# A change to a kernel

A Trainium2 kernel in raw Bass. Each change is traced through the code before it is run; then its result is given, and at the end why.

## The inputs

From the reference program:

~~~python
kernel_name = 'mk_gnn_preln_d2_gnn_r8_32da44'
~~~

The reference program's inputs, by name, type and shape:

~~~text
x: float32 [6250, 64]
src: int32 [200000]
dst: int32 [200000]
edge_attr_64: float32 [200000, 64]
L0_gnn_W: float32 [64, 64]
L0_gnn_b: float32 [64]
L1_gnn_msg_W1: float32 [192, 64]
L1_gnn_msg_b1: float32 [64]
L1_gnn_msg_W2: float32 [64, 64]
L1_gnn_msg_b2: float32 [64]
L1_gnn_upd_W1: float32 [128, 64]
L1_gnn_upd_b1: float32 [64]
L1_gnn_upd_W2: float32 [64, 64]
L1_gnn_upd_b2: float32 [64]
~~~

## The kernel

This version passes the check below. Parts that the changes do not touch are left out, as marked.

~~~python
import concourse.bass as bass
from concourse import mybir
from concourse.alu_op_type import AluOpType as ALU
# ... lines 4 to 10 stand in the diff
    E = src.shape[0]
    P = 128
    NB = 50
    NP = NB * P
    NFULL, NREST = N // P, N % P
    T = 8
    SB = T * P
    NSB = -(-E // SB)
    U = 4
    NIT = NSB // U
    assert NSB % U == 0 and NP >= N + 64
    CH = -(-E // (P * P))
    COLS = CH * P
    W = 64
# ... lines 25 to 30 stand in the diff
    b_dram = nc.dram_tensor("b_rows", (NP, D), f32, kind="Internal").ap()
    cnt_dram = nc.dram_tensor("count_by_node", (NB, P), f32, kind="Internal").ap()
    def wide(ap, axis, n):
        shape = list(ap.shape)
        shape[axis] = n
        return ap.broadcast_to(shape)
    ctx = ExitStack()
    with ctx:
        def sb(name, shape, dt=f32):
            return ctx.enter_context(nc.sbuf_tensor(name, shape, dt))
        def sem(name):
            return ctx.enter_context(nc.semaphore(name))
# ... lines 43 to 49 stand in the diff
        b_l0 = sb("b_l0", [P, D])
        w_ab = sb("w_ab", [P, 2 * D])
        b_msg1 = sb("b_msg1", [P, D])
# ... lines 53 to 56 left out
        raw = sb("raw", [P, CH, P], i32)
        rawf = sb("rawf", [P, CH, P])
        srci = sb("srci", [P, COLS], i32)
        dstf = sb("dstf", [P, COLS])
        rel = sb("rel", [P, NSB, T])
        tmp_e = sb("tmp_e", [P, NSB, T])
        base_fast = sb("base_fast", [P, NSB])
        base = sb("base", [P, NSB])
        base_i = sb("base_i", [1, NSB], i32)
        base_pass = sb("base_pass", [P, NSB])
        bad = sb("bad", [P, 1])
        general = sb("general", [P, 1])
        fast = sb("fast", [P, 1])
        passes_i = sb("passes_i", [1, 1], i32)
        X = sb("X", [P, NB, D])
        H = sb("H", [P, NB + 1, D])
        Y = sb("Y", [P, NB, D])
        Z = sb("Z", [P, NB, D])
        hT = sb("hT", [P, NB * P])
# ... lines 76 to 78 left out
        acc = sb("acc", [D + 1, NP])
        s1 = sb("s1", [P, NB])
# ... lines 81 to 84 left out
        cnt = sb("cnt", [P, NB])
        cntT = sb("cntT", [NB, P])
# ... lines 87 to 101 stand in the diff
        s_x = sem("s_x")
        s_wt = sem("s_wt")
        s_tab = sem("s_tab")
        s_v = sem("s_v")
        s_rawf = sem("s_rawf")
        s_tabT = sem("s_tabT")
        s_srci = sem("s_srci")
# ... lines 109 to 112 left out
        s_bad = sem("s_bad")
        s_badp = sem("s_badp")
        s_mode = sem("s_mode")
# ... lines 116 to 121 left out
        s_tr = sem("s_tr")
        s_trc = sem("s_trc")
        s_mm = sem("s_mm")
        s_mmc = sem("s_mmc")
        s_cntT = sem("s_cntT")
        s_cntTc = sem("s_cntTc")
        s_cntd = sem("s_cntd")
        s_cntr = sem("s_cntr")
        s_gd = sem("s_gd")
        s_abd = sem("s_abd")
        s_stT = sem("s_stT")
        s_stc = sem("s_stc")
        s_gelu_in = sem("s_gelu_in")
        s_gelu = sem("s_gelu")
        s_deg = sem("s_deg")
        s_dsq = sem("s_dsq")
# ... lines 138 to 145 stand in the diff
        s_u2c = sem("s_u2c")
        s_u3 = sem("s_u3")
        s_u3c = sem("s_u3c")
        s_aclr = sem("s_aclr")
# ... lines 150 to 164 stand in the diff
        added = sem("added")
        relu_done = sem("relu_done")
        E_ROWS = E // P - (CH - 1) * P
        E_REST = E - (E // P) * P
        src_v, dst_v = (t[0:(CH - 1) * P * P].rearrange("(c q e) -> q c e", q=P, e=P) for t in (src, dst))
# ... lines 170 to 172 left out
        def for_superblocks(eng, step):
            with eng.Fori(0, NIT - 1) as i:
                for k in range(U):
# ... lines 176 to 181 stand in the diff
            sp.wait_ge(s_pad, 1)
            for n, (view, t) in enumerate(((dst_v, dst), (src_v, src))):
                if n:
                    sp.wait_ge(s_rawf, 1)
                sp.dma_start(raw[:, 0:CH - 1, :], view).then_inc(s_raw[n], 16)
                sp.dma_start(raw[0:E_ROWS, CH - 1, :],
                             t[(CH - 1) * P * P:TAIL].rearrange("(q e) -> q e", e=P)).then_inc(s_raw[n], 16)
# ... lines 189 to 205 left out
            sp.dma_start(src_dram, srci[:, :]).then_inc(s_srcd, 16)
            sp.wait_ge(s_srcd, 16)
            sp.wait_ge(s_cntTc, 1)
            sp.dma_start(cnt_dram, cntT[:, :]).then_inc(s_cntd, 16)
            sp.wait_ge(s_cntd, 16)
            sp.wait_ge(s_acc0, 1)
            sp.dma_start(acc[D:D + 1, :], cnt_dram.rearrange("(a b) p -> a (b p)", a=1)).then_inc(s_cntr, 16)
            sp.wait_ge(s_mmc, NB // T + 1)
# ... lines 214 to 224 stand in the diff
            sp.wait_ge(s_abd, 32)
            def load_superblock(r, s, k, tiles, rest):
                sp.wait_ge(summed[1], r * NSB + s + 1)
                if rest is None:
                    for half in range(2):
                        sp.dma_start(eo[:, k, half * 4:half * 4 + 4, 0:D],
                                     edge_x[bass.ds(s * SB + half * 4 * P, 4 * P), :].rearrange("(t p) d -> p t d", p=P)
# ... lines 232 to 236 left out
                b0 = sp.value_load(base_i[0:1, bass.ds(s, 1)], min_val=0, max_val=NP - W)
# ... lines 238 to 254 left out
            sp.dma_start(out[0:NFULL * P, :].rearrange("(b p) d -> p b d", p=P), Y[:, 0:NFULL, :]).then_inc(s_out, 16)
            sp.dma_start(out[NFULL * P:N, :], Y[0:NREST, NFULL, :]).then_inc(s_out, 16)
            sp.wait_ge(s_out, 32)
            sp.wait_ge(s_cntr, 16)
            sp.wait_ge(s_gd, 16)
# ... lines 260 to 266 stand in the diff
            nc.gpsimd.memset(zeros[:, :], 0.0).then_inc(s_const, 1)
            pool.wait_ge(s_const, 1)
            nc.gpsimd.affine_select(out=ident[:, :], in_=ones[:, :], compare_op=ALU.is_equal, fill=0.0, base=0,
                                    pattern=[[-1, P]], channel_multiplier=1).then_inc(s_const, 1)
            nc.gpsimd.affine_select(out=first_row[:, :], in_=ones[:, :], compare_op=ALU.is_equal, fill=0.0, base=0,
# ... lines 272 to 299 stand in the diff
            def link(ins):
                chain[0] += 1
                ins.then_inc(s_v, 1)
                dve.wait_ge(s_v, chain[0])
            V = nc.vector
# ... lines 305 to 313 stand in the diff
            for c in range(0, CH, 4):
                m = min(4, CH - c)
                dve.wait_ge(s_tabT, c // 4 + 1)
                link(V.tensor_copy(dsti[:, c * P:(c + m) * P], psum[:, c // 4, 0:m * P]))
                link(V.tensor_copy(dstf[:, c * P:(c + m) * P], psum[:, c // 4, 0:m * P]))
            V.memset(s1[:, :], 0.0).then_inc(s_dst_ready, 1)
            link(V.tensor_scalar(dsti[:, :], dsti[:, :], 127, None, ALU.bitwise_and))
            link(V.tensor_copy(dlo, dsti[:, 0:NSB * T]))
# ... lines 322 to 327 stand in the diff
                    cols = bass.ds((2 * i + k) * T, T)
                    V.tensor_tensor(one_lo[:, k, :, :], digit[:, :, :],
                                    wide(dlo_b[:, cols].rearrange("p (c t) -> p c t", c=1), 1, P), ALU.is_equal)
# ... lines 331 to 358 stand in the diff
            dve.wait_ge(s_dsq, 1)
# ... lines 360 to 366 stand in the diff
                link(V.tensor_reduce(s1[:, :], X[:, :, :], AX, ALU.add))
                link(V.tensor_scalar(mean[:, :], s1[:, :], 1.0 / D, None, ALU.mult))
                link(V.tensor_tensor(Y[:, :, :], X[:, :, :], bc(mean), ALU.subtract))
                link(V.tensor_tensor(Z[:, :, :], Y[:, :, :], Y[:, :, :], ALU.mult))
                V.tensor_reduce(s2[:, :], Z[:, :, :], AX, ALU.add).then_inc(s_var[n], 1)
                dve.wait_ge(s_std[n], 1)
                link(V.reciprocal(rstd[:, :], std[:, :]))
                V.scalar_tensor_tensor(H[:, 1:NB + 1, :], Y[:, :, :], 0.0, bc(rstd), ALU.max, ALU.mult).then_inc(s_hready[n], 1)
            def edge_pass_setup(r, layer):
# ... lines 376 to 380 left out
                V.tensor_tensor(rel[:, :, :], dst3, base3, ALU.subtract).then_inc(s_pass[layer], 1)
                dve.wait_ge(s_pass[layer], r + 1)
                dve.sem_inc(s_turn[2], 1)
            s_setup = [None]
            def link_r(ins):
                n, r, s, per = s_setup[0]
                s_setup[0] = (n + 1, r, s, per)
# ... lines 388 to 396 stand in the diff
                m = min(4, NB - c)
                dve.wait_ge(s_tr, c // 4 + 1)
                V.tensor_copy(hT[0:D, c * P:(c + m) * P], psum[0:D, (c // 4) % 2, 0:m * P]).then_inc(s_trc, 1)
            for c in range(0, NB, T):
                m = min(T, NB - c)
                dve.wait_ge(s_mm, c // T + 1)
# ... lines 403 to 420 stand in the diff
                        V.tensor_tensor(msg[:, k % 2, :, :], psum[:, 4 + k % 2, :].rearrange("p (t d) -> p t d", d=D),
                                        rows[:, k, :, :], ALU.add).then_inc(added, 1)
                    def add_sums(i, k, b0):
                        n = r * NSB + i * U + k
                        dve.wait_ge(acc_add[layer], n + 2)
                        dve.wait_ge(summed[layer], n + U + 1)
                        V.tensor_tensor(acc[0:D, bass.ds(b0, W)], acc[0:D, bass.ds(b0, W)], psum[0:D, 6 + k % 2, 0:W],
                                        ALU.add).then_inc(acc_add[layer], 1)
                    def step(i, k, last):
                        b0 = dve.value_load(base_i[0:1, bass.ds(i * U + k, 1)], min_val=0, max_val=NP - W)
                        if not last or k + 3 < U:
                            onehots_of(*ahead(i, k, 3))
                        if layer == 1:
                            add_rows(i, k)
                        add_sums(i, k, b0)
                    if layer == 1:
                        dve.wait_ge(counts_reset[1], r + 1)
                        dve.sem_inc(s_turn[2], 1)
                    for k in range(3):
# ... lines 440 to 474 stand in the diff
                q = c // 512
                dve.wait_ge(s_u1, q + 1)
                V.tensor_copy(hT[0:D, c:c + m], psum[0:D, q % 2, 0:m]).then_inc(s_u1c, 1)
            dve.wait_ge(s_u1, NP // 512 + 1)
            V.memset(acc[D:D + 1, :], 1.0).then_inc(s_one_row, 1)
            for c in range(0, NB, T):
                m = min(T, NB - c)
                dve.wait_ge(s_u3, c // T + 1)
                V.tensor_tensor(Y[:, c:c + m, :], psum[:, 4 + (c // T) % 2, 0:m * D].rearrange("p (b d) -> p b d", d=D),
# ... lines 484 to 496 stand in the diff
            passes = act.value_load(passes_i[0:1, 0:1], min_val=1, max_val=PASSES)
            with act.Fori(0, passes) as r:
                def copy_transposed(i, k, older):
                    n = r * NSB + i * U + k
# ... lines 501 to 509 left out
                def step(i, k, last):
                    if not last or k + 2 < U:
                        copy_transposed(*ahead(i, k, 2), True)
                    relu(i, k)
# ... lines 514 to 516 left out
            act.wait_ge(s_wt, 11 * 16)
            for c in range(0, NP, 512):
                m = min(512, NP - c)
                q = c // 512
                act.wait_ge(s_u2, q + 1)
                nc.scalar.activation(acc[0:D, c:c + m], psum[0:D, 2 + q % 2, 0:m], ACT.Relu, bias=b_upd1[:, :]).then_inc(s_u2c, 1)
# ... lines 523 to 529 stand in the diff
                    ins = TT.transpose(psum[:, c // 4, (c % 4) * P:(c % 4 + 1) * P], rawf[:, c, :], ident[:, :])
                    if c % 4 == 3 or c == CH - 1:
# ... lines 532 to 538 stand in the diff
                for k in range(2):
                    pe.wait_ge(s_oh, 2 * i + k + 1)
                    for t in range(T):
# ... lines 542 to 552 stand in the diff
                c = b // 4
                if b % 4 == 0 and c >= 2:
                    pe.wait_ge(s_trc, c - 1)
                ins = TT.transpose(psum[0:D, c % 2, (b % 4) * P:(b % 4 + 1) * P], H[:, b + 1, :], ident[:, :])
                if b % 4 == 3 or b == NB - 1:
                    ins.then_inc(s_tr, 1)
            pe.wait_ge(s_wt, 11 * 16)
            pe.wait_ge(s_trc, (NB + 3) // 4)
            for b in range(NB):
                c = b // T
                if b % T == 0 and c >= 2:
                    pe.wait_ge(s_mmc, c - 1)
                ins = TT.matmul(psum[:, 2 + c % 2, (b % T) * D:(b % T + 1) * D], hT[0:D, b * P:(b + 1) * P], w_l0[:, :],
                                start=True, stop=True)
                if b % T == T - 1 or b == NB - 1:
                    ins.then_inc(s_mm, 1)
# ... lines 569 to 592 stand in the diff
                if b % T == 0 and c >= 2:
                    pe.wait_ge(s_stc, c)
                ins = TT.transpose(psum[:, c % 2, (b % T) * D:(b % T + 1) * D], acc[0:D, b * P:(b + 1) * P], ident[0:D, 0:D])
                if b % T == T - 1 or b == NB - 1:
                    ins.then_inc(s_stT, 1)
            pe.wait_ge(s_hready[1], 1)
            for b in range(NB):
# ... lines 600 to 602 left out
                ins = TT.transpose(psum[:, c % 2, (b % 4) * P:(b % 4 + 1) * P],
# ... lines 604 to 643 left out
                def step(i, k, last):
                    if not last or k + 2 < U:
                        transpose_edges(*ahead(i, k, 2))
                    if not last or k + 1 < U:
                        edge_and_target_terms(*ahead(i, k, 1))
                    sum_messages(i, k)
# ... lines 650 to 695 left out
~~~

## The check

Each version is built for the chip and then run in the instruction-level simulator with its race detector on. The run must end, and the outputs must be finite and agree with the reference within bounds. A version can fail by a data race, a semaphore race, a deadlock, NaN or inf, wrong values, a read of memory that it has not written, or a refusal by the build. The simulator fills memory that was never written with NaN and refuses most reads of bytes that still belong to an earlier tile.

## Change 1, to the kernel above

~~~diff
--- before.py
+++ after.py
@@ -4,7 +4,7 @@
 from contextlib import ExitStack
 def gnn_two_layers(nc: bass.Bass, x, src, dst, edge_x, l0_w, l0_b, msg_w1, msg_b1, msg_w2, msg_b2,
                    upd_w1, upd_b1, upd_w2, upd_b2, out):
-    f32, i32, bf16 = mybir.dt.float32, mybir.dt.int32, mybir.dt.bfloat16
+    f32, i32, bf16, fp16 = mybir.dt.float32, mybir.dt.int32, mybir.dt.bfloat16, mybir.dt.float16
     ACT = mybir.ActivationFunctionType
     AX = mybir.AxisListType.X
     N, D = x.shape
@@ -25,6 +25,18 @@
     PASSES = -(-N // W)
     HI = 50
     LN_EPS = 1e-5
+    SLOTS = 8
+    HS = -(-N // P)
+    KEYS = HS * SLOTS
+    BT = P // SLOTS
+    NPART = 3
+    BW = 2 * W
+    MB, MS = 10, 8
+    NMIX = 7
+    NCB = NMIX * MB
+    S0 = NCB * BT // T
+    assert S0 + NMIX * MS == NSB and MS % U == 0 and MB % 2 == 0
+    ADDS = MB + MS
     src_dram = nc.dram_tensor("src_by_tile", (P, COLS), i32, kind="Internal").ap()
     g_dram = nc.dram_tensor("g_rows", (NP, D), f32, kind="Internal").ap()
     a_dram = nc.dram_tensor("a_rows", (NP, D), f32, kind="Internal").ap()
@@ -43,7 +55,8 @@
         ident = sb("ident", [P, P])
         first_row = sb("first_row", [P, P])
         ones = sb("ones", [P, P])
-        iota_w = sb("iota_w", [P, W])
+        iota_bw = sb("iota_bw", [P, BW])
+        iota_w = iota_bw[:, 0:W]
         digit = sb("digit", [P, P, T], bf16)
         eps_t = sb("eps_t", [P, 1])
         w_l0 = sb("w_l0", [D, D])
@@ -87,15 +100,31 @@
         dis = sb("dis", [P, NB])
         idx = sb("idx", [P, U, T], i32)
         rows = sb("rows", [P, U, T, D])
-        eo = sb("eo", [P, U, T, 2 * D])
+        work = sb("work", [P, (HS + 1) * NPART * D // 2])
+        gtab = work[:, :].bitcast(bf16).rearrange("p (h k d) -> p h k d", k=NPART, d=D)
+        eo = work[:, 0:U * T * 2 * D].rearrange("p (u t d) -> p u t d", u=U, t=T)
         wb = sb("wb", [P, U, D])
         eoT = sb("eoT", [P, 2, T, P])
+        onehot0 = eoT[:, :, :, :].rearrange("p a t e -> p (a t e)").rearrange("p (u t c) -> p u t c", u=U, t=T)
         msg = sb("msg", [P, 2, T, D])
+        counts = hT[:, 0:HS * P].bitcast(bf16).rearrange("p (a h m) -> p a h m", a=2, h=HS)
+        keys = Z[:, :, :].rearrange("p b d -> p (b d)")[:, 0:BT * KEYS // 2].bitcast(fp16).rearrange("p (t k) -> p t k", t=BT)
+        key_digit = sb("key_digit", [P, KEYS], fp16)
+        key_of = raw[:, :, :].rearrange("p c e -> p (c e)")[:, 0:NSB * T].bitcast(f32)
+        raw_flat = rawf[:, :, :].rearrange("p c e -> p (c e)")
+        src_lo_i = raw_flat[:, 0:NSB * T].bitcast(i32)
+        src_lo = raw_flat[:, 0:NSB * T // 2].bitcast(bf16)
+        expand = rows[:, :, :, :].rearrange("p u t d -> p (u t d)")[:, 0:T * P].rearrange("p (q m) -> p q m", m=P)
+        slot_i = sb("slot_i", [P, 1], i32)
+        slot = sb("slot", [P, 1])
+        slot_node = sb("slot_node", [P, CH * T])
+        slot_tmp = sb("slot_tmp", [P, NCB])
+        part = sb("part", [P, 2, D])
+        slot_oh = sb("slot_oh", [P, 2, BW])
         one_lo = sb("one_lo", [P, 2, P, T], bf16)
         one_hi = sb("one_hi", [P, 2, HI, T], bf16)
         zeros = sb("zeros", [P, P], bf16)
         psum = ctx.enter_context(nc.psum_tensor("psum", [P, 8, 512], f32))
-        wT = hT
         s_const = sem("s_const")
         s_pad = sem("s_pad")
         s_raw = [sem("s_raw_dst"), sem("s_raw_src")]
@@ -138,8 +167,8 @@
         s_dis = sem("s_dis")
         s_acc0 = sem("s_acc0")
         s_wc = sem("s_wc")
-        s_pass = [sem("s_pass0"), sem("s_pass1")]
-        s_pdone = [sem("s_pdone0"), sem("s_pdone1")]
+        s_pass = [sem(f"s_pass{l}") for l in range(3)]
+        s_pdone = [sem(f"s_pdone{l}") for l in range(3)]
         s_u1 = sem("s_u1")
         s_u1c = sem("s_u1c")
         s_u2 = sem("s_u2")
@@ -150,15 +179,23 @@
         s_one_row = sem("s_one_row")
         s_turn = [sem("s_turn_pool"), sem("s_turn_sp"), sem("s_turn_dve"), sem("s_turn_pe")]
         s_out = sem("s_out")
-        idx_in = [[sem(f"idx_in{l}_{k}") for k in range(U)] for l in range(2)]
-        gathered = [[sem(f"gathered{l}_{k}") for k in range(U)] for l in range(2)]
-        rows_free = [sem("rows_free0")]
-        onehot = [sem(f"onehot{l}") for l in range(2)]
-        summed = [sem(f"summed{l}") for l in range(2)]
-        acc_add = [sem(f"acc_add{l}") for l in range(2)]
+        idx_in = [[sem(f"idx_in{l}_{k}") for k in range(U)] for l in range(3)]
+        gathered = [[sem(f"gathered{l}_{k}") for k in range(U)] for l in range(3)]
+        onehot = [sem(f"onehot{l}") for l in range(3)]
+        summed = [sem(f"summed{l}") for l in range(3)]
+        acc_add = [sem(f"acc_add{l}") for l in range(3)]
+        key_ready = sem("key_ready")
+        counted = sem("counted")
+        evacuated = sem("evacuated")
+        multiplied = sem("multiplied")
+        part_ready = sem("part_ready")
+        placed = sem("placed")
+        s_gtab = sem("s_gtab")
+        s_tile0 = sem("s_tile0")
+        s_slots = sem("s_slots")
         e_in = [sem(f"e_in{k}") for k in range(U)]
         b_in = [sem(f"b_in{k}") for k in range(U)]
-        counts_reset = [sem(f"counts_reset{l}") for l in range(2)]
+        counts_reset = [sem(f"counts_reset{l}") for l in range(3)]
         transposed = sem("transposed")
         eoT_ready = sem("eoT_ready")
         pre_done = sem("pre_done")
@@ -176,6 +213,16 @@
                     step(i, k, False)
             for k in range(U):
                 step(NIT - 1, k, True)
+        def mixed_bodies(eng, step):
+            for j in range(MB):
+                step(0, j)
+            with eng.Fori(1, NMIX) as i:
+                for j in range(MB):
+                    step(i, j)
+        def place_gathered(k):
+            return 2 + 2 * k
+        def place_counted(j):
+            return j if j < 2 else 2 * j - 1
         block = ctx.enter_context(nc.Block())
         @block.sync
         def _(sp):
@@ -214,11 +261,16 @@
             sp.dma_start(g_dram.rearrange("(b p) d -> p b d", p=P), Y[:, :, :]).then_inc(s_gd, 16)
             sp.wait_ge(s_mode, 1)
             passes = sp.value_load(passes_i[0:1, 0:1], min_val=1, max_val=PASSES)
-            with sp.Fori(0, passes) as r:
-                with sp.Fori(0, NIT) as i:
-                    for k in range(U):
-                        sp.wait_ge(rows_free[0], r * NSB + i * U + k + 1)
-                        sp.dma_start(idx[:, k, :], src_dram[:, bass.ds((i * U + k) * T, T)]).then_inc(idx_in[0][k], 16)
+            with sp.Fori(0, NMIX) as i:
+                for k in range(MS):
+                    sp.wait_ge(summed[0], i * MS + k + 1)
+                    sp.dma_start(idx[:, k % U, :], src_dram[:, bass.ds((i * MS + k + S0) * T, T)]).then_inc(idx_in[0][k % U], 16)
+            with sp.If(passes > 1):
+                with sp.Fori(0, passes) as r:
+                    with sp.Fori(0, NIT) as i:
+                        for k in range(U):
+                            sp.wait_ge(summed[2], r * NSB + i * U + k + 1)
+                            sp.dma_start(idx[:, k, :], src_dram[:, bass.ds((i * U + k) * T, T)]).then_inc(idx_in[2][k], 16)
             sp.wait_ge(s_mmc, 2 * (NB // T + 1))
             sp.dma_start(a_dram.rearrange("(b p) d -> p b d", p=P), Y[:, :, :]).then_inc(s_abd, 16)
             sp.dma_start(b_dram.rearrange("(b p) d -> p b d", p=P), Z[:, :, :]).then_inc(s_abd, 16)
@@ -260,7 +312,7 @@
         @block.gpsimd
         def _(pool):
             nc.gpsimd.memset(ones[:, :], 1.0).then_inc(s_const, 1)
-            nc.gpsimd.iota(iota_w[:, :], [[1, W]], base=0, channel_multiplier=0,
+            nc.gpsimd.iota(iota_bw[:, :], [[1, BW]], base=0, channel_multiplier=0,
                            allow_small_or_imprecise_dtypes=True).then_inc(s_const, 1)
             nc.gpsimd.iota(digit[:, :, :], [[1, P], [0, T]], base=0, channel_multiplier=0,
                            allow_small_or_imprecise_dtypes=True).then_inc(s_const, 1)
@@ -272,28 +324,42 @@
                                     pattern=[[0, P]], channel_multiplier=1).then_inc(s_const, 1)
             nc.gpsimd.memset(base_pass[:, :], 0.0).then_inc(s_const, 1)
             nc.gpsimd.memset(eps_t[:, :], LN_EPS).then_inc(s_const, 1)
+            nc.gpsimd.iota(key_digit[:, :], [[1, KEYS]], base=0, channel_multiplier=0,
+                           allow_small_or_imprecise_dtypes=True).then_inc(s_const, 1)
+            nc.gpsimd.iota(slot_i[:, :], [[0, 1]], base=0, channel_multiplier=1).then_inc(s_const, 1)
+            nc.gpsimd.memset(expand, 1.0).then_inc(s_const, 1)
+            pool.wait_ge(s_const, 11)
+            nc.gpsimd.affine_select(out=expand.rearrange("p q (j s) -> p q j s", s=SLOTS),
+                                    in_=expand.rearrange("p q (j s) -> p q j s", s=SLOTS),
+                                    compare_op=ALU.is_equal, fill=0.0, base=0,
+                                    pattern=[[-BT, T], [-1, BT], [0, SLOTS]], channel_multiplier=1).then_inc(s_const, 1)
             pool.wait_ge(s_mode, 1)
             passes = pool.value_load(passes_i[0:1, 0:1], min_val=1, max_val=PASSES)
-            for layer, table in ((0, g_dram), (1, a_dram)):
-                if layer == 0:
-                    pool.wait_ge(s_gd, 16)
-                else:
-                    pool.wait_ge(s_abd, 32)
-                used = (summed[0], added)[layer]
-                pool.sem_inc(counts_reset[layer], 1)
+            def gather(ring, k, visit, table):
+                pool.wait_ge(idx_in[ring][k], 16 * visit)
+                pool.sem_inc(s_turn[0], 1)
+                for t in range(T):
+                    pool.indirect_dma_start(out=rows[:, k, t, :], out_offset=None, in_=table,
+                                            in_offset=bass.IndirectOffsetOnAxis(ap=idx[:, k, t:t + 1], axis=0)
+                                            ).then_inc(gathered[ring][k], 16)
+            def gather_passes(ring, used, table):
+                pool.sem_inc(counts_reset[ring], 1)
                 with pool.Fori(0, passes) as r:
                     with pool.Fori(0, NIT) as i:
                         for k in range(U):
-                            pool.wait_ge(idx_in[layer][k], 16 * (r * NIT + i + 1))
-                            pool.sem_inc(s_turn[0], 1)
-                            for t in range(T):
-                                pool.indirect_dma_start(out=rows[:, k, t, :], out_offset=None, in_=table,
-                                                        in_offset=bass.IndirectOffsetOnAxis(ap=idx[:, k, t:t + 1], axis=0)
-                                                        ).then_inc(gathered[layer][k], 16)
+                            gather(ring, k, r * NIT + i + 1, table)
                     pool.wait_ge(used, (r + 1) * NSB + U)
                     pool.sem_inc(s_turn[0], 1)
-                    pool.inc_swdge_sem(gathered[layer], [16 * T * NIT] * U, mode="sub")
-                    pool.sem_inc(counts_reset[layer], 1)
+                    pool.inc_swdge_sem(gathered[ring], [16 * T * NIT] * U, mode="sub")
+                    pool.sem_inc(counts_reset[ring], 1)
+            pool.wait_ge(s_gd, 16)
+            with pool.Fori(0, NMIX) as i:
+                for k in range(MS):
+                    gather(0, k % U, i * (MS // U) + k // U + 1, g_dram)
+            with pool.If(passes > 1):
+                gather_passes(2, summed[2], g_dram)
+            pool.wait_ge(s_abd, 32)
+            gather_passes(1, added, a_dram)
         @block.vector
         def _(dve):
             chain = [0]
@@ -305,9 +371,8 @@
             V.memset(raw[:, CH - 1, :], -1000).then_inc(s_pad, 1)
             V.memset(X[:, :, :], 0.0).then_inc(s_pad, 1)
             link(V.memset(H[:, :, :], 0.0))
-            link(V.memset(acc[:, :], 0.0))
-            V.memset(eo[:, :, :, :], 0.0).then_inc(s_acc0, 1)
-            dve.wait_ge(s_const, 8)
+            V.memset(acc[:, :], 0.0).then_inc(s_acc0, 1)
+            dve.wait_ge(s_const, 12)
             dve.wait_ge(s_raw[0], 48)
             link(V.tensor_copy(rawf[:, :, :], raw[:, :, :]))
             V.memset(raw[:, CH - 1, :], 0).then_inc(s_rawf, 1)
@@ -322,6 +387,36 @@
             link(V.tensor_tensor(dhi, dstf[:, 0:NSB * T], dlo, ALU.subtract))
             link(V.tensor_scalar(dhi_b, dhi, 1.0 / P, None, ALU.mult))
             link(V.tensor_copy(dlo_b, dlo))
+            link(V.tensor_scalar(slot_i[:, :], slot_i[:, :], SLOTS - 1, None, ALU.bitwise_and))
+            link(V.tensor_copy(slot[:, :], slot_i[:, :]))
+            link(V.memset(bad[:, :], 0.0))
+            def count_bad(t, ap, limit, op, valid=None):
+                link(V.tensor_scalar(t, ap, limit, None, op))
+                if valid is not None:
+                    link(V.scalar_tensor_tensor(t, valid, 0.0, t, ALU.is_ge, ALU.mult))
+                link(V.tensor_reduce(general[:, :], t, AX, ALU.add))
+                link(V.tensor_tensor(bad[:, :], bad[:, :], general[:, :], ALU.add))
+            rel2 = rel[:, :, :].rearrange("p s t -> p (s t)")
+            tmp2 = tmp_e[:, :, :].rearrange("p s t -> p (s t)")
+            dst2 = dstf[:, 0:NSB * T]
+            dve.wait_ge(s_tile0, 1)
+            link(V.tensor_tensor(rel2, dst2, psum[:, 0:4, :].rearrange("p a e -> p (a e)")[:, 0:NSB * T], ALU.subtract))
+            count_bad(tmp2, rel2, float(SLOTS), ALU.is_ge)
+            count_bad(tmp2, rel2, 0.0, ALU.is_lt, valid=dst2)
+            dve.wait_ge(s_raw[1], 48)
+            dve.wait_ge(s_slots, 1)
+            V.tensor_copy(rawf[:, :, :], raw[:, :, :]).then_inc(s_rawf, 1)
+            for c in range(0, CH, 4):
+                m = min(4, CH - c)
+                dve.wait_ge(s_tabT, (CH + 3) // 4 + c // 4 + 1)
+                ins = V.tensor_copy(srci[:, c * P:(c + m) * P], psum[:, c // 4, 0:m * P])
+            ins.then_inc(s_srci, 1)
+            dve.wait_ge(s_srci, 1)
+            link(V.tensor_scalar(src_lo_i, srci[:, 0:NSB * T], P - 1, None, ALU.bitwise_and))
+            link(V.tensor_copy(tmp2, src_lo_i))
+            link(V.tensor_tensor(key_of, srci[:, 0:NSB * T], tmp2, ALU.subtract))
+            link(V.tensor_copy(src_lo, tmp2))
+            link(V.scalar_tensor_tensor(key_of, key_of, float(SLOTS) / P, rel2, ALU.mult, ALU.add))
             with dve.Fori(0, NSB // 2) as i:
                 for k in range(2):
                     dve.wait_ge(s_hfree, 2 * i + k + 1)
@@ -331,28 +426,30 @@
                     last = V.tensor_tensor(one_hi[:, k, :, :], digit[:, 0:HI, :],
                                            wide(dhi_b[:, cols].rearrange("p (c t) -> p c t", c=1), 1, HI), ALU.is_equal)
                     last.then_inc(s_oh, 1)
-            dve.wait_ge(s_raw[1], 48)
-            V.tensor_copy(rawf[:, :, :], raw[:, :, :]).then_inc(s_rawf, 1)
-            for c in range(0, CH, 4):
-                m = min(4, CH - c)
-                dve.wait_ge(s_tabT, (CH + 3) // 4 + c // 4 + 1)
-                ins = V.tensor_copy(srci[:, c * P:(c + m) * P], psum[:, c // 4, 0:m * P])
-            ins.then_inc(s_srci, 1)
             dve.wait_ge(s_basep, 1)
             link(V.tensor_copy(base_fast[:, :], psum[:, 5, 0:NSB]))
             dst3 = dstf[:, 0:NSB * T].rearrange("p (s t) -> p s t", t=T)
             fast3 = wide(base_fast[:, :].rearrange("p (s t) -> p s t", t=1), 2, T)
             link(V.tensor_tensor(rel[:, :, :], dst3, fast3, ALU.subtract))
-            link(V.tensor_scalar(tmp_e[:, :, :], rel[:, :, :], float(W), None, ALU.is_ge))
-            link(V.tensor_reduce(bad[:, :], tmp_e[:, :, :], mybir.AxisListType.XY, ALU.add))
-            link(V.tensor_scalar(tmp_e[:, :, :], rel[:, :, :], 0.0, None, ALU.is_lt))
-            link(V.scalar_tensor_tensor(tmp_e[:, :, :], dst3, 0.0, tmp_e[:, :, :], ALU.is_ge, ALU.mult))
-            link(V.tensor_reduce(general[:, :], tmp_e[:, :, :], mybir.AxisListType.XY, ALU.add))
-            V.tensor_tensor(bad[:, :], bad[:, :], general[:, :], ALU.add).then_inc(s_bad, 1)
+            count_bad(tmp2, rel2, float(W), ALU.is_ge)
+            count_bad(tmp2, rel2, 0.0, ALU.is_lt, valid=dst2)
+            node3 = slot_node[:, :].rearrange("p (c q) -> p c q", q=T)
+            link(V.tensor_copy(node3, psum[:, 5, 256:256 + CH * T].rearrange("p (q c) -> p c q", q=T)))
+            link(V.tensor_scalar(slot_node[:, :], slot_node[:, :], slot[:, :], None, ALU.add))
+            block_base = base_fast[:, :].rearrange("p (b two) -> p b two", two=2)[:, 0:NCB, 0]
+            link(V.tensor_tensor(slot_node[:, 0:NCB], slot_node[:, 0:NCB], block_base, ALU.subtract))
+            count_bad(slot_tmp[:, :], slot_node[:, 0:NCB], float(BW), ALU.is_ge)
+            count_bad(slot_tmp[:, :], slot_node[:, 0:NCB], 0.0, ALU.is_lt)
+            V.memset(s1[:, :], 0.0).then_inc(s_bad, 1)
             dve.wait_ge(s_badp, 1)
             link(V.tensor_scalar(general[:, :], psum[:, 6, 0:1], 0.5, None, ALU.is_ge))
             link(V.tensor_scalar(fast[:, :], general[:, :], -1.0, 1.0, ALU.mult, ALU.add))
+            for t in (slot_node[:, 0:NCB], rel2):
+                link(V.tensor_scalar(t, t, 1000.0, fast[:, :], ALU.add, ALU.mult))
+                link(V.tensor_scalar(t, t, -1000.0, None, ALU.add))
+            link(V.tensor_copy(base_i[:, :], base_fast[0:1, :]))
             V.tensor_scalar(passes_i[:, :], general[0:1, :], float(PASSES - 1), 1.0, ALU.mult, ALU.add).then_inc(s_mode, 1)
+            dve.wait_ge(s_mode, 1)
             dve.wait_ge(s_hist, 1)
             link(V.tensor_copy(cnt[:, :], psum[:, 4, 0:NB]))
             V.tensor_scalar(s2[:, :], cnt[:, :], 1.0, None, ALU.add).then_inc(s_deg, 1)
@@ -360,7 +457,7 @@
             V.reciprocal(dis[:, :], std[:, :]).then_inc(s_dis, 1)
             dve.wait_ge(s_dis, 1)
             dve.wait_ge(s_cntT, 1)
-            V.tensor_copy(cntT[:, :], psum[0:NB, 5, 0:P]).then_inc(s_cntTc, 1)
+            V.tensor_copy(cntT[:, :], psum[0:NB, 7, 0:P]).then_inc(s_cntTc, 1)
             def bc(t):
                 return wide(t[:, :].rearrange("p (b d) -> p b d", d=1), 2, D)
             def layer_norm_relu(n):
@@ -388,9 +485,8 @@
                 ins.then_inc(s, 1)
                 dve.wait_ge(s, r * per + n + 1)
             def window_onehots(s, out_slot):
-                return V.tensor_tensor(out_slot[:, :, D:2 * D], wide(iota_w[:, :].rearrange("p (t c) -> p t c", t=1), 1, T),
+                return V.tensor_tensor(out_slot, wide(iota_w.rearrange("p (t c) -> p t c", t=1), 1, T),
                                        wide(rel2[:, bass.ds(s * T, T)].rearrange("p (t c) -> p t c", c=1), 2, W), ALU.is_equal)
-            rel2 = rel[:, :, :].rearrange("p s t -> p (s t)")
             dve.wait_ge(s_x, 32)
             layer_norm_relu(0)
             for c in range(0, NB, 4):
@@ -403,18 +499,69 @@
                 g3 = wide(dis[:, c:c + m].rearrange("p (b d) -> p b d", d=1), 2, D)
                 V.tensor_tensor(Y[:, c:c + m, :], psum[:, 2 + (c // T) % 2, 0:m * D].rearrange("p (b d) -> p b d", d=D), g3,
                                 ALU.mult).then_inc(s_mmc, 1)
+            dve.wait_ge(s_mmc, (NB + T - 1) // T)
+            link(V.tensor_copy(gtab[:, :, 0, :], Y[:, :, :]))
+            link(V.tensor_tensor(Z[:, :, :], Y[:, :, :], gtab[:, :, 0, :], ALU.subtract))
+            link(V.tensor_copy(gtab[:, :, 1, :], Z[:, :, :]))
+            link(V.tensor_tensor(Z[:, :, :], Z[:, :, :], gtab[:, :, 1, :], ALU.subtract))
+            V.tensor_copy(gtab[:, :, 2, :], Z[:, :, :]).then_inc(s_gtab, 1)
+            dve.wait_ge(s_gtab, 1)
             passes = dve.value_load(passes_i[0:1, 0:1], min_val=1, max_val=PASSES)
-            for layer in range(2):
-                if layer == 1:
-                    link(V.memset(base_pass[:, :], 0.0))
-                    link(V.memset(acc[0:D, :], 0.0))
+            def count_onehots(i, j, g):
+                tile = i * MB * BT + j * BT + g * T
+                dve.wait_ge(counted, tile + T)
+                V.tensor_tensor(one_lo[:, g, :, :], digit[:, :, :],
+                                wide(src_lo[:, bass.ds(tile, T)].rearrange("p (c t) -> p c t", c=1), 1, P), ALU.is_equal)
+                for t in range(T):
+                    V.tensor_scalar(keys[:, g * T + t, :], key_digit[:, :], key_of[:, bass.ds(tile + t, 1)], None,
+                                    ALU.is_equal).then_inc(key_ready, 1)
+            def slot_sums(i, j):
+                V.tensor_scalar(slot_oh[:, j % 2, :], iota_bw[:, :], slot_node[:, bass.ds(i * MB + j - 2, 1)], None, ALU.is_equal)
+                dve.wait_ge(multiplied, i * MB + j + 1)
+                V.tensor_reduce(part[:, j % 2, :], psum[:, 4 + j % 2, 0:NPART * D].rearrange("p (k d) -> p d k", d=D), AX,
+                                ALU.add).then_inc(part_ready, 1)
+            def add_counted(i, j, b0):
+                dve.wait_ge(placed, i * MB + j - 1)
+                dve.wait_ge(acc_add[0], i * ADDS + place_counted(j) + 1)
+                V.tensor_tensor(acc[0:D, bass.ds(b0, BW)], acc[0:D, bass.ds(b0, BW)], psum[0:D, 6, P:P + BW],
+                                ALU.add).then_inc(acc_add[0], 1)
+            def mixed_step(i, j):
+                started = not isinstance(i, int) or i * MB + j >= 2
+                if started:
+                    b0 = dve.value_load(base_i[0:1, bass.ds((i * MB + j - 2) * 2, 1)], min_val=0, max_val=NP - BW)
+                if 2 <= j:
+                    g0 = dve.value_load(base_i[0:1, bass.ds(i * MS + j - 2 + S0, 1)], min_val=0, max_val=NP - W)
+                if j < MS:
+                    dve.wait_ge(summed[0], i * MS + j + 1)
+                    window_onehots(i * MS + j + S0, onehot0[:, j % U]).then_inc(onehot[0], 1)
+                count_onehots(i, j, 0)
+                if started:
+                    slot_sums(i, j)
+                count_onehots(i, j, 1)
+                if 2 <= j:
+                    dve.wait_ge(summed[0], i * MS + j - 2 + U + 1)
+                    dve.wait_ge(acc_add[0], i * ADDS + place_gathered(j - 2) + 1)
+                    V.tensor_tensor(acc[0:D, bass.ds(g0, W)], acc[0:D, bass.ds(g0, W)], psum[0:D, 6 + j % 2, 0:W],
+                                    ALU.add).then_inc(acc_add[0], 1)
+                if started:
+                    add_counted(i, j, b0)
+                else:
+                    dve.sem_inc(acc_add[0], 1)
+            mixed_bodies(dve, mixed_step)
+            for j in range(2):
+                b0 = dve.value_load(base_i[0:1, (NCB + j - 2) * 2:(NCB + j - 2) * 2 + 1], min_val=0, max_val=NP - BW)
+                slot_sums(NMIX, j)
+                add_counted(NMIX, j, b0)
+            dve.wait_ge(acc_add[0], NMIX * ADDS + 3)
+            def edge_passes(layer):
                 with dve.Fori(0, passes) as r:
                     s_setup[0] = (0, r, s_pdone[layer], 4)
                     edge_pass_setup(r, layer)
                     def onehots_of(i, k):
                         n = r * NSB + i * U + k
                         dve.wait_ge(summed[layer], n + 1)
-                        window_onehots(i * U + k, eo[:, k]).then_inc(onehot[layer], 1)
+                        out_slot = eo[:, k, :, D:2 * D] if layer == 1 else onehot0[:, k]
+                        window_onehots(i * U + k, out_slot).then_inc(onehot[layer], 1)
                     def add_rows(i, k):
                         dve.wait_ge(gathered[1][k], 16 * T * (i + 1))
                         dve.wait_ge(pre_done, r * NSB + i * U + k + 1)
@@ -440,35 +587,39 @@
                         onehots_of(0, k)
                     for_superblocks(dve, step)
                 dve.wait_ge(acc_add[layer], passes * NSB + 2)
-                link(V.memset(s1[:, :], 0.0))
-                if layer == 0:
-                    V.memset(s1[:, :], 0.0).then_inc(s_stc, 1)
-                    for c in range(0, NB, T):
-                        m = min(T, NB - c)
-                        dve.wait_ge(s_stT, c // T + 1)
-                        V.tensor_tensor(Z[:, c:c + m, :], psum[:, (c // T) % 2, 0:m * D].rearrange("p (b d) -> p b d", d=D),
-                                        Y[:, c:c + m, :], ALU.add).then_inc(s_stc, 1)
-                    link(V.tensor_tensor(X[:, :, :], X[:, :, :], H[:, 1:NB + 1, :], ALU.add))
-                    dve.wait_ge(s_stc, (NB + T - 1) // T + 1)
-                    link(V.tensor_tensor(Z[:, :, :], Z[:, :, :], bc(dis), ALU.mult))
-                    dve.wait_ge(s_wt, 11 * 16)
-                    b3 = wide(b_l0[:, :].rearrange("p (b d) -> p b d", b=1), 1, NB)
-                    V.tensor_tensor(Z[:, :, :], Z[:, :, :], b3, ALU.add).then_inc(s_gelu_in, 1)
-                    dve.wait_ge(s_gelu, 1)
-                    link(V.tensor_tensor(X[:, :, :], X[:, :, :], Z[:, :, :], ALU.add))
-                    layer_norm_relu(1)
-                    for c in range(0, NB, 4):
-                        m = min(4, NB - c)
-                        dve.wait_ge(s_tr, (NB + 3) // 4 + c // 4 + 1)
-                        V.tensor_copy(hT[D:2 * D, c * P:(c + m) * P], psum[D:2 * D, (c // 4) % 2, 0:m * P]).then_inc(s_trc, 1)
-                    for c in range(0, NB, T):
-                        m = min(T, NB - c)
-                        dve.wait_ge(s_mm, (NB + T - 1) // T + c // T + 1)
-                        j = 2 + 2 * ((c // T) % 2)
-                        ps3 = psum[:, j:j + 2, :].rearrange("p a (b d) -> p (a b) d", d=2 * D)[:, 0:m, :]
-                        V.tensor_copy(Y[:, c:c + m, :], ps3[:, :, 0:D])
-                        b1 = wide(b_msg1[:, :].rearrange("p (b d) -> p b d", b=1), 1, m)
-                        V.tensor_tensor(Z[:, c:c + m, :], ps3[:, :, D:2 * D], b1, ALU.add).then_inc(s_mmc, 1)
+                dve.sem_inc(s_turn[2], 1)
+            with dve.If(passes > 1):
+                edge_passes(2)
+            link(V.memset(base_pass[:, :], 0.0))
+            V.memset(s1[:, :], 0.0).then_inc(s_stc, 1)
+            for c in range(0, NB, T):
+                m = min(T, NB - c)
+                dve.wait_ge(s_stT, c // T + 1)
+                V.tensor_tensor(Z[:, c:c + m, :], psum[:, (c // T) % 2, 0:m * D].rearrange("p (b d) -> p b d", d=D),
+                                Y[:, c:c + m, :], ALU.add).then_inc(s_stc, 1)
+            link(V.tensor_tensor(X[:, :, :], X[:, :, :], H[:, 1:NB + 1, :], ALU.add))
+            dve.wait_ge(s_stc, (NB + T - 1) // T + 1)
+            link(V.tensor_tensor(Z[:, :, :], Z[:, :, :], bc(dis), ALU.mult))
+            dve.wait_ge(s_wt, 11 * 16)
+            b3 = wide(b_l0[:, :].rearrange("p (b d) -> p b d", b=1), 1, NB)
+            V.tensor_tensor(Z[:, :, :], Z[:, :, :], b3, ALU.add).then_inc(s_gelu_in, 1)
+            dve.wait_ge(s_gelu, 1)
+            link(V.tensor_tensor(X[:, :, :], X[:, :, :], Z[:, :, :], ALU.add))
+            layer_norm_relu(1)
+            for c in range(0, NB, 4):
+                m = min(4, NB - c)
+                dve.wait_ge(s_tr, (NB + 3) // 4 + c // 4 + 1)
+                V.tensor_copy(hT[D:2 * D, c * P:(c + m) * P], psum[D:2 * D, (c // 4) % 2, 0:m * P]).then_inc(s_trc, 1)
+            for c in range(0, NB, T):
+                m = min(T, NB - c)
+                dve.wait_ge(s_mm, (NB + T - 1) // T + c // T + 1)
+                j = 2 + 2 * ((c // T) % 2)
+                ps3 = psum[:, j:j + 2, :].rearrange("p a (b d) -> p (a b) d", d=2 * D)[:, 0:m, :]
+                V.tensor_copy(Y[:, c:c + m, :], ps3[:, :, 0:D])
+                b1 = wide(b_msg1[:, :].rearrange("p (b d) -> p b d", b=1), 1, m)
+                V.tensor_tensor(Z[:, c:c + m, :], ps3[:, :, D:2 * D], b1, ALU.add).then_inc(s_mmc, 1)
+            link(V.memset(acc[0:D, :], 0.0))
+            edge_passes(1)
             V.memset(s1[:, :], 0.0).then_inc(s_aclr, 1)
             for c in range(0, NP, 512):
                 m = min(512, NP - c)
@@ -484,13 +635,21 @@
                                 X[:, c:c + m, :], ALU.add).then_inc(s_u3c, 1)
         @block.scalar
         def _(act):
-            act.wait_ge(s_const, 8)
+            act.wait_ge(s_const, 12)
             def sqrt_var(n):
                 act.wait_ge(s_var[n], 1)
                 nc.scalar.activation(std[:, :], s2[:, :], ACT.Sqrt, bias=eps_t[:, :], scale=1.0 / D).then_inc(s_std[n], 1)
             act.wait_ge(s_deg, 1)
             nc.scalar.activation(std[:, :], s2[:, :], ACT.Sqrt).then_inc(s_dsq, 1)
             sqrt_var(0)
+            def evacuate(i, j):
+                act.wait_ge(multiplied, i * MB + j + 1)
+                for t in range(BT):
+                    act.wait_ge(counted, i * MB * BT + j * BT + t + 1 + BT)
+                    nc.scalar.activation(counts[:, j % 2, :, t * SLOTS:(t + 1) * SLOTS],
+                                         psum[:, t % 4, 0:KEYS].rearrange("p (h m) -> p h m", m=SLOTS), ACT.Copy
+                                         ).then_inc(evacuated, 1)
+            mixed_bodies(act, evacuate)
             act.wait_ge(s_gelu_in, 1)
             nc.scalar.activation(Z[:, :, :], Z[:, :, :], ACT.Gelu).then_inc(s_gelu, 1)
             sqrt_var(1)
@@ -523,7 +682,7 @@
         @block.tensor
         def _(pe):
             TT = nc.tensor
-            pe.wait_ge(s_const, 8)
+            pe.wait_ge(s_const, 12)
             def index_transposes(n):
                 pe.wait_ge(s_rawf, n + 1)
                 for c in range(CH):
@@ -532,7 +691,15 @@
                         ins.then_inc(s_tabT, 1)
             index_transposes(0)
             pe.wait_ge(s_dst_ready, 1)
+            for c in range(0, NSB * T, 512):
+                m = min(512, NSB * T - c)
+                ins = TT.matmul(psum[:, c // 512, 0:m], first_row[:, :], dstf[:, c:c + m], start=True, stop=True)
+            ins.then_inc(s_tile0, 1)
             TT.matmul(psum[:, 5, 0:NSB], first_row[:, :], dstf[:, 0:NSB * T:T], start=True, stop=True).then_inc(s_basep, 1)
+            for q in range(T):
+                ins = TT.matmul(psum[:, 5, 256 + q * CH:256 + (q + 1) * CH], expand[:, q, :], rawf[:, :, 0], start=True, stop=True)
+            ins.then_inc(s_slots, 1)
+            index_transposes(1)
             TT.matmul(psum[:, 4, 0:HI], zeros[:, :], zeros[:, 0:HI], start=True, stop=False)
             pe.sem_inc(s_hfree, 2)
             with pe.Fori(0, NSB // 2) as i:
@@ -542,11 +709,10 @@
                         ins = TT.matmul(psum[:, 4, 0:HI], one_lo[:, k, :, t], one_hi[:, k, :, t], start=False, stop=False)
                     ins.then_inc(s_hfree, 1)
             TT.matmul(psum[:, 4, 0:HI], zeros[:, :], zeros[:, 0:HI], start=False, stop=True).then_inc(s_hist, 1)
-            index_transposes(1)
             pe.wait_ge(s_bad, 1)
             TT.matmul(psum[:, 6, 0:1], ones[:, :], bad[:, :], start=True, stop=True).then_inc(s_badp, 1)
             pe.wait_ge(s_dis, 1)
-            TT.transpose(psum[0:NB, 5, 0:P], cnt[:, :], ident[:, :]).then_inc(s_cntT, 1)
+            TT.transpose(psum[0:NB, 7, 0:P], cnt[:, :], ident[:, :]).then_inc(s_cntT, 1)
             pe.wait_ge(s_hready[0], 1)
             pe.wait_ge(s_srci, 1)
             for b in range(NB):
@@ -569,24 +735,68 @@
             passes = pe.value_load(passes_i[0:1, 0:1], min_val=1, max_val=PASSES)
             pe.wait_ge(s_mmc, (NB + T - 1) // T)
             pe.wait_ge(s_acc0, 1)
-            pe.sem_inc(summed[0], U)
-            pe.sem_inc(rows_free[0], U)
-            pe.sem_inc(acc_add[0], 2)
-            with pe.Fori(0, passes) as r:
-                pe.wait_ge(counts_reset[0], r + 1)
-                pe.sem_inc(s_turn[3], 1)
-                with pe.Fori(0, NIT) as i:
-                    for k in range(U):
-                        n = r * NSB + i * U + k
-                        pe.wait_ge(onehot[0], n + 1)
-                        pe.wait_ge(gathered[0][k], 16 * T * (i + 1))
-                        pe.wait_ge(acc_add[0], n + 1)
-                        for t in range(T):
-                            ins = TT.matmul(psum[0:D, 6 + k % 2, 0:W], rows[:, k, t, :], eo[:, k, t, D:2 * D],
-                                            start=(t == 0), stop=(t == T - 1))
-                        ins.then_inc(summed[0], 1)
-                        pe.wait_ge(summed[0], n + U + 1)
-                        pe.sem_inc(rows_free[0], 1)
+            pe.wait_ge(s_gtab, 1)
+            for credited, n in ((counted, BT), (evacuated, 4), (multiplied, 2), (part_ready, 2), (summed[0], U), (acc_add[0], 1)):
+                pe.sem_inc(credited, n)
+            def multiply(i, j, q, of):
+                if q == 0:
+                    pe.wait_ge(evacuated, (i * MB + j) * BT + 4)
+                    pe.wait_ge(part_ready, i * MB + j)
+                for h in range(q * HS // of, (q + 1) * HS // of):
+                    ins = TT.matmul(psum[:, 4 + (j + 1) % 2, 0:NPART * D], counts[:, (j + 1) % 2, h, :],
+                                    gtab[:, h, :, :].rearrange("p k d -> p (k d)"), start=(h == 0), stop=(h == HS - 1))
+                if q == of - 1:
+                    ins.then_inc(multiplied, 1)
+            def place(i, j):
+                pe.wait_ge(part_ready, i * MB + j + 1)
+                if not isinstance(i, int) or i * MB + j >= 3:
+                    pe.wait_ge(acc_add[0], i * ADDS + (place_counted(j - 1) + 2 if j else 1))
+                TT.matmul(psum[0:D, 6, P:P + BW], part[:, j % 2, :], slot_oh[:, j % 2, :], start=True, stop=True).then_inc(placed, 1)
+            def sum_gathered(i, k):
+                pe.wait_ge(onehot[0], i * MS + k + 1)
+                pe.wait_ge(gathered[0][k % U], 16 * T * (i * (MS // U) + k // U + 1))
+                if k >= 2:
+                    pe.wait_ge(acc_add[0], i * ADDS + place_gathered(k - 2) + 2)
+                elif not isinstance(i, int):
+                    pe.wait_ge(acc_add[0], i * ADDS + (place_gathered(MS + k - 2) + 2 - ADDS))
+                for t in range(T):
+                    ins = TT.matmul(psum[0:D, 6 + k % 2, 0:W], rows[:, k % U, t, :], onehot0[:, k % U, t, :],
+                                    start=(t == 0), stop=(t == T - 1))
+                ins.then_inc(summed[0], 1)
+            def mixed_step(i, j):
+                first = isinstance(i, int) and i * MB + j
+                for t in range(BT):
+                    tile = i * MB * BT + j * BT + t
+                    pe.wait_ge(key_ready, tile + 1)
+                    pe.wait_ge(evacuated, tile + 1)
+                    TT.matmul(psum[:, t % 4, 0:KEYS], one_lo[:, t // T, :, t % T], keys[:, t, :],
+                              start=True, stop=True).then_inc(counted, 1)
+                    if t >= 2 and (not isinstance(i, int) or first >= 1):
+                        multiply(i, j, t - 2, BT - 2)
+                    if t == 4 and (not isinstance(i, int) or first >= 2):
+                        place(i, j)
+                if j < MS:
+                    sum_gathered(i, j)
+            mixed_bodies(pe, mixed_step)
+            multiply(NMIX, 0, 0, 1)
+            place(NMIX, 0)
+            place(NMIX, 1)
+            with pe.If(passes > 1):
+                pe.sem_inc(summed[2], U)
+                pe.sem_inc(acc_add[2], 2)
+                with pe.Fori(0, passes) as r:
+                    pe.wait_ge(counts_reset[2], r + 1)
+                    pe.sem_inc(s_turn[3], 1)
+                    with pe.Fori(0, NIT) as i:
+                        for k in range(U):
+                            n = r * NSB + i * U + k
+                            pe.wait_ge(onehot[2], n + 1)
+                            pe.wait_ge(gathered[2][k], 16 * T * (i + 1))
+                            pe.wait_ge(acc_add[2], n + 1)
+                            for t in range(T):
+                                ins = TT.matmul(psum[0:D, 6 + k % 2, 0:W], rows[:, k, t, :], onehot0[:, k, t, :],
+                                                start=(t == 0), stop=(t == T - 1))
+                            ins.then_inc(summed[2], 1)
             pe.wait_ge(s_stc, 1)
             for b in range(NB):
                 c = b // T
~~~

### Trace

1. The hunks in order.
 - Constants: SLOTS, HS, KEYS, BT=16, MB=10, MS=8, NMIX=7, NCB=70, S0=140, ADDS=18. The assert gives NSB=196, so NIT=49 and CH=13.
 - Buffers: `iota_bw`; `work` carrying `gtab` and `eo`; `onehot0` over `eoT`; `counts` over `hT`; `keys` over Z; `key_of` over raw; `src_lo` over rawf; `expand` over rows; new small tiles; `wT` removed.
 - Semaphores: third ring (index 2), `rows_free` dropped, `key_ready`, `counted`, `evacuated`, `multiplied`, `part_ready`, `placed`, `s_gtab`, `s_tile0`, `s_slots`.
 - SP and Pool: 56 gathered superblocks, old passes under `If(passes > 1)`.
 - DVE: source indices moved before the histogram, new checks, `gtab` split, mixed loop.
 - ACT: `evacuate` from banks 0-3. PE: count (0-3), multiply (4/5), place (6), gather sums (6/7); `cntT` moves to bank 7.

2. Shapes. `link(V.tensor_copy(gtab[:, :, 0, :], Y[:, :, :]))` needs HS+1 = NB = 50, so HS=49 and KEYS=392. `work` has 50*192/2 = 4800 words; `eo` takes 4096. `keys` takes 3136 of Z's 3200 words. `counts` takes 6272 of `hT`'s 6400 words, which is 2*49*128 bf16. `onehot0` is 2048 words, as is `eoT`. A count output of 392 fp32 fits one bank. fp16 represents 0..391 exactly, and bf16 represents src_lo 0..127 exactly. SBUF growth is roughly 6 KiB; the full total cannot be formed.

3. Constants on Pool: eight old increments, then key_digit 9, slot_i 10, expand 11, wait 11, affine_select 12. The consumers' `wait_ge(s_const, 12)` matches. `expand` selects partition 16q+j, so `slot_node[c*8+q]` belongs to block c*8+q. Gathers overwrite rows only after `s_gd`, behind the PE reads of `expand`. Closed.

4. Aliases. Does `key_of` overwrite raw too soon? The copy raw to rawf increments `s_rawf`, PE transposes, and DVE waits `s_tabT` 5..8 before writing. PE's reads of the dst form of rawf are covered by `s_slots`. `src_lo` is written after `src_lo_i` was copied out under `link`. Banks 0-3 hold tile0 until DVE reads them, and `index_transposes(1)` waits for the later `s_rawf`. `dlo_b` and `dhi_b` are defined in lines left out, so their overlap with `rel` or `tmp_e` cannot be judged.

5. Count pipeline, n = 10i+j. PE needs `evacuated >= tile+1`, credit 4: tile 4 reuses bank 0 only after tile 0 left it. DVE needs `counted >= tile+8`, credit 16: tile 16 waits 24, so tiles 0..7 are done and `one_lo[:,0]` and keys 0..7 are free. ACT at n=2 waits `multiplied >= 3`, so block 0's counts were consumed. Multiply at n waits `evacuated >= 16n+4`, all of block n-1. `slot_sums` at n=2 waits `multiplied >= 3` and reads bank 4, which multiply wrote at n=1; multiply at n=3 waits `part_ready >= 3`. Banks 0-5 close.

6. Order of adds to acc. Credit is 1, and steps 0 and 1 give `sem_inc`. Index 2 is gathered 0, 3 counted at step 2, 4 gathered 1, ..., 17 counted at step 9: 18 in all. The tail waits 127, 128 and finally `NMIX * ADDS + 3` = 129 = 1+126+2. `placed >= n-1`: the first place, at n=2, gives 1; the tail needs 69 and 70, and place runs 70 times. No deadlock: each wait points to an earlier step or to earlier lines of the same step.

7. Gathers. SP waits `summed[0] >= n+1` with credit 4, so idx and rows slot n%4 are free after superblock n-4. The visit number i*2+k//4+1 matches 16 per idx load and 128 per eight gathers. The old passes use ring 2. Closed.

8. General mode. `slot_node` and `rel2` become -1000, so the placed and gathered contributions are zero. `b0` has bound NP-BW=6272 and `g0` NP-W=6336. With HS=49, node numbers are at most 6271. Padding tiles lie past tile 1119, so counting never meets them. The three bf16 parts give close to fp32 precision.

9. Later phases. The `eo` memset is gone, but `eo[k=3]` has been loaded by earlier superblocks before the partial last one; stale finite values meet zero one-hots. `hT` and Z return to DVE after PE finished with them, through `s_stT`. Mixed bf16 × fp16 matmul operands are new; the Trainium skill does not say whether that is refused.

10. Bank 6. Place writes `psum[0:D, 6, P:P + BW]`, while even k writes `psum[0:D, 6 + k % 2, 0:W]`. The bytes are disjoint, columns 128:256 and 0:64, but bank and partitions 0-63 are the same. The skill page on PSUM states that two engines in one bank and quadrant collide even at disjoint columns, and that a guard must be by bank and quadrant, not by address. Do the waits separate PE from DVE there?

11. Take i=1, j=2. DVE adds gathered 0 at index 2 (acc_add becomes 18+4=22), then runs `add_counted`, which reads bank 6 columns 128:256 and raises acc_add to 23. PE, after its count tiles, enters `sum_gathered(1, 2)`: `pe.wait_ge(acc_add[0], i * ADDS + place_gathered(k - 2) + 2)` = 18+2+2 = 22. It is released by the gathered add and starts eight matmuls writing bank 6 while DVE goes directly on to read bank 6 in `add_counted`. PE waits for no 23, and DVE's `placed` wait was already met by place at t==4 of this step. Nothing orders the two.

12. Is an overlap likely in time? Place and the remaining count tiles precede `sum_gathered` on PE, and the last tile needs the last key DVE made just before the gathered add. Both engines therefore reach this point close together, and the same increment frees both. Steps j=4 and 6 repeat it (wait 18+8 against index 18+7 still running for j=4). Odd k uses bank 7 and is clean.

13. A second pair: `place(i, j)` waits only for counted add j-1, while DVE's gathered add at even j reads bank 6 with no wait on `placed`. That too is unordered, though PE will normally place during the second `count_onehots`, before the read.

14. Could PE order cover it? PE keeps its own writes in order, which protects accumulation bits: each gather group of eight is contiguous and place is a single start/stop matmul. It does not order DVE reads. A byte-wise race check would find all bytes of bank 6 ordered: columns 0:64 by the gathered waits, columns 128:256 by `placed` and the counted waits.

15. Weighing. Counters, tails, aliases and values close. The fault found is the bank 6 sharing, present in every mixed iteration with even j and met in the first (j=2 of i=0: PE waits 4, DVE reads until 5). It shows as a PSUM bank conflict if the check works by bank; if it works by byte, the version would pass. The forecast is a data race of the bank-conflict kind, with the pass close behind.

Verdict before the run: it fails with a data race (chance of passing: 46 in 100).

### Result

The version failed with a data race.

~~~text
PsumBankConflict: PSUM bank conflict (core 0): PE WRITE(psum) and the earlier DVE READ(psum) both use PSUM bank 6, partitions 0-31, and nothing orders them: the earlier instruction is DVE instruction #556 and engine PE is only synchronized with DVE instructions through #546.
Prior Instruction I-1440 : DVE TensorTensor out=[dt.float32@acc_set:R[DVE_tmp_1443][[6400, 64], [1, 64]]] in=[dt.float32@acc_set:R[DVE_tmp_1443][[6400, 64], [1, 64]], dt.float32@psum_set+3072:[[4096, 64], [1, 64]]] op=AluOpType.add  update:S[acc_add0]++1
Current Instruction I-6081 :  PE Matmult wait:S[part_ready]>=3 out=[dt.float32@psum_set+3200:[[4096, 64], [1, 128]]] in=[dt.float32@slot_oh_set:[[256, 128], [1, 128]], dt.float32@part_set:[[128, 128], [1, 64]]] start_tensor_calc=True stop_tensor_calc=True tile_size=(128, 64) tile_position=(0, 0)  update:S[placed]++1
~~~

## Trying a fix

Step 13 found it: `place` writes +3200, DVE's gathered add reads +3072, both in bank 6; `part_ready>=3` precedes that read. Step 11's reverse pair shares the bank. Moving place to the bank that `slot_sums` has just released cures both; only the tail then needs a wait.

~~~diff
--- before.py
+++ after.py
@@ -524,5 +524,5 @@
                 dve.wait_ge(placed, i * MB + j - 1)
                 dve.wait_ge(acc_add[0], i * ADDS + place_counted(j) + 1)
-                V.tensor_tensor(acc[0:D, bass.ds(b0, BW)], acc[0:D, bass.ds(b0, BW)], psum[0:D, 6, P:P + BW],
+                V.tensor_tensor(acc[0:D, bass.ds(b0, BW)], acc[0:D, bass.ds(b0, BW)], psum[0:D, 4 + j % 2, 2 * P:2 * P + BW],
                                 ALU.add).then_inc(acc_add[0], 1)
             def mixed_step(i, j):
@@ -752,5 +752,5 @@
                 if not isinstance(i, int) or i * MB + j >= 3:
                     pe.wait_ge(acc_add[0], i * ADDS + (place_counted(j - 1) + 2 if j else 1))
-                TT.matmul(psum[0:D, 6, P:P + BW], part[:, j % 2, :], slot_oh[:, j % 2, :], start=True, stop=True).then_inc(placed, 1)
+                TT.matmul(psum[0:D, 4 + j % 2, 2 * P:2 * P + BW], part[:, j % 2, :], slot_oh[:, j % 2, :], start=True, stop=True).then_inc(placed, 1)
             def sum_gathered(i, k):
                 pe.wait_ge(onehot[0], i * MS + k + 1)
@@ -779,4 +779,5 @@
                     sum_gathered(i, j)
             mixed_bodies(pe, mixed_step)
+            pe.wait_ge(acc_add[0], NMIX * ADDS + 1)
             multiply(NMIX, 0, 0, 1)
             place(NMIX, 0)
~~~

Place at block step n follows `slot_sums` through `part_ready`; the open multiply uses the other bank. Multiply n+1 reuses place's bank after `key_ready` from DVE's next step, hence after `add_counted`. The tail lacks keys, so it waits for 127, which add 69 supplies without needing the tail. Columns 256:384 clear the 192 multiplied ones. The remaining risk is a second fault in later phases, hidden so far; a pass is likely. Chance of passing: 84 in 100.

The patched version passed the check.

The pass bears out that the printed bank sharing was the fault. It does not test the tail wait alone, and the patched version was not run on a chip. The patch cures: no bank of the mixed loop now has PE writing while an unordered DVE read is open. It gives up one overlap, the tail multiply beside the counted add of block step 69. Extra `acc_add` waits before each write to bank 6 would be another place to mend.

## Why change 1 failed

The message and the Trainium skill's PSUM page decide it: accesses by two engines are guarded by bank and quadrant, not by column. That page measured collisions at disjoint columns, with wrong data, so on the chip such an overlap in time can raise the error and give wrong data.

Before the change, neither the mixed loop nor its second user of bank 6 existed. In the layer 0 pass loop the gathered stream had the bank to itself, and each group's write followed the add that had read the bank's previous sum.

The trace in hindsight. Step 10 decided it, by bank and quadrant; step 13 holds the reported pair, while step 11 put another pair first (`sum_gathered` against the counted add). That pair is real in the code, not run to a report; the patched version has neither.

False in step 13: "PE will normally place during the second `count_onehots`, before the read"; the message has the DVE read as the earlier access. Also "waits only for counted add j-1": at i=0, j=2 the `acc_add` wait is skipped.

The doubts on space and on bf16 with fp16 operands are settled for build and simulator by the patched version. Step 9's `eo[k=3]` rested on lines left out; step 8's padding claim follows from the printed NSB = 196, which leaves no padding before tile 1560.

To carry over. When a second matmul stream is placed in free columns of a PSUM bank, check every PE write there against every read or write of that bank and quadrant by another engine, whatever the columns, including the first trips where a wait is skipped.
